# A change to a kernel

A Trainium2 kernel in raw Bass. Each change is traced through the code before it is run; then its result is given, and at the end why.

## The inputs

From the reference program:

~~~python
kernel_name = 'mk_gnn_ffn_d2_gnn_r16_51b405'
~~~

The reference program's inputs, by name, type and shape:

~~~text
x: float32 [6250, 256]
src: int32 [100000]
dst: int32 [100000]
L0_gnn_W1: float32 [256, 256]
L0_gnn_W2: float32 [256, 256]
L0_gnn_b: float32 [256]
L0_ffn_attention_mask: float32 [8, 1, 1, 256]
L0_ffn_wr: float32 [256, 1]
L0_ffn_br: float32 [1]
L0_ffn_w1: float32 [256, 1024]
L0_ffn_b1: float32 [1024]
L0_ffn_w2: float32 [1024, 256]
L0_ffn_b2: float32 [256]
L1_gnn_W: float32 [256, 256]
L1_gnn_att_src: float32 [8, 32]
L1_gnn_att_dst: float32 [8, 32]
L1_gnn_bias: float32 [256]
L1_gnn_W_res: float32 [256, 256]
L1_gnn_ln1_g: float32 [256]
L1_gnn_ln1_b: float32 [256]
L1_gnn_ln2_g: float32 [256]
L1_gnn_ln2_b: float32 [256]
L1_gnn_ffn_w1: float32 [256, 1024]
L1_gnn_ffn_b1: float32 [1024]
L1_gnn_ffn_w2: float32 [1024, 256]
L1_gnn_ffn_b2: float32 [256]
L1_ffn_Wr: float32 [256, 8]
L1_ffn_br: float32 [8]
L1_ffn_W1: float32 [8, 256, 256]
L1_ffn_b1: float32 [8, 256]
L1_ffn_g1: float32 [8, 256]
L1_ffn_be1: float32 [8, 256]
L1_ffn_m1: float32 [8, 256]
L1_ffn_v1: float32 [8, 256]
L1_ffn_W2: float32 [8, 256, 256]
L1_ffn_b2: float32 [8, 256]
L1_ffn_g2: float32 [8, 256]
L1_ffn_be2: float32 [8, 256]
L1_ffn_m2: float32 [8, 256]
L1_ffn_v2: float32 [8, 256]
L1_ffn_Wo: float32 [8, 256, 256]
L1_ffn_bo: float32 [8, 256]
~~~

## The kernel

This version passes the check below. Parts that the changes do not touch are left out, as marked.

~~~python
from collections import namedtuple
from contextlib import ExitStack
import numpy as np
import concourse.bass as bass
from concourse import mybir
F32 = mybir.dt.float32
F32R = mybir.dt.float32r
BF16 = mybir.dt.bfloat16
I32 = mybir.dt.int32
U32 = mybir.dt.uint32
ALU = mybir.AluOpType
ACT = mybir.ActivationFunctionType
AX = mybir.AxisListType
P = 128
# ... lines 15 to 17 left out
D = 256
E = 100000
NG = 784
WN = 96
WU = 12 * P
NW = 66
DEV = 44
NU = 391
NJ = 196
# ... lines 27 to 34 left out
RP = 3
# ... lines 36 to 40 left out
GROUPS = [list(range(4 * g, min(4 * g + 4, NT))) for g in range(13)]
SGROUPS = GROUPS[:11] + [[44, 45], [46, 47], [48]]
HALVES = [tiles[i:i + 2] for tiles in SGROUPS for i in (0, 2) if tiles[i:i + 2]]
LGROUPS = [[0]] + [list(range(4 * g + 1, 4 * g + 5)) for g in range(12)]
# ... lines 45 to 47 left out
LHALF = [LHALF_OF[tiles[0]] for tiles in LGROUPS]
NI = 8 * len(LGROUPS)
# ... lines 50 to 53 left out
RA = 10
RO = 3
# ... lines 56 to 61 left out
class Awaited:
    def __init__(self, eng):
        self.eng, self.seen = eng, {}
    def wait_ge(self, sem, value):
        if self.seen.get(id(sem), 0) < value:
            self.seen[id(sem)] = value
            self.eng.wait_ge(sem, value)
# ... lines 69 to 75 left out
    def done(self, ins):
        self.eng.wait_ge(self.sem, self.mark(ins))
# ... lines 78 to 95 left out
    own.mark(v.scalar_tensor_tensor(out=TA[:, sl], in0=TA[:, sl], scalar=0.25, in1=TA[:, sl],
                                    op0=ALU.mult, op1=ALU.mult))
# ... lines 98 to 101 left out
def window_tiles(w):
    low = max(0, WN * w - DEV)
# ... lines 104 to 165 left out
def prep_pool_weights(po, b, S):
    for n in range(24):
        po.wait_ge(S.w_hi, n + 1)
        po.tensor_tensor(b.MWS[:, n % RS, 1, :], b.MWs[:, n % RS, :], b.MWS[:, n % RS, 0, :].bitcast(F32),
                         ALU.subtract).then_inc(S.w_lo, 1)
def prep_sp(nc, c, b, S, A):
# ... lines 172 to 177 left out
    for i in (0, 2, 4, 6):
        sp.dma_start(c.X[:, 7 * i:7 * i + 7, :], xv[:, 7 * i:7 * i + 7, :]).then_inc(c.x_in[i], 16)
# ... lines 180 to 189 left out
def prep_act(nc, c, b, S, A):
# ... lines 191 to 193 left out
    for i in (1, 3, 5):
        a.dma_start(c.X[:, 7 * i:7 * i + 7, :], xv[:, 7 * i:7 * i + 7, :]).then_inc(c.x_in[i], 16)
# ... lines 196 to 200 left out
def prep_pool(nc, c, b, S, A):
# ... lines 202 to 211 left out
    for i in range(2):
        cols = slice(WU // 2 * i, WU // 2 * i + WU // 2)
        po.tensor_scalar(b.DRB[:, cols], b.DRF[:, cols], b.HB[:, i:i + 1], None, ALU.subtract).then_inc(S.row_rel, 1)
def prep_pe(nc, c, b, S):
    pe, PB = nc.tensor, c.PB
# ... lines 217 to 223 left out
    v, PB = nc.vector, c.PB
    on = Awaited(v)
    own = Own(v, S.dve)
# ... lines 227 to 278 left out
    own.done(v.scalar_tensor_tensor(out=b.DV[:, 1, :], in0=b.DV[:, 1, :], scalar=-1.0, in1=b.DV[:, 1, :], op0=ALU.mult,
                                    op1=ALU.max))
# ... lines 281 to 291 left out
    S = named(nc, c, "prep", "dve iota src_in dst_in ol hist deg degroot var std table tab0_out w_hi w_lo "
                           "rows_in row_num row_rel row_out raw_in0 raw_in1 raw_in2 raw_in3 split_out0 split_out1 split_out2 split_out3")
# ... lines 294 to 300 left out
def general_targets(nc, c, b, G, A):
    dst = b.WIN[:, :, :].rearrange("p a b -> p (a b)")[:, 0:NG]
    nc.sync.dma_start(dst.bitcast(I32), A["dst"]).then_inc(G.row, 16)
    nc.vector.wait_ge(G.row, 16)
    nc.vector.tensor_copy(dst, dst.bitcast(I32)).then_inc(G.sum, 1)
    nc.all_engine_barrier()
    nc.gpsimd.sem_clear(G.row)
# ... lines 308 to 310 left out
def general_source_pool(po, c, b, G, g, row, table):
    po.tensor_copy(b.IX[:, 0:1], c.SRCL[:, bass.ds(g, 1)]).then_inc(G.sum, 1)
    po.wait_ge(G.sum, 1)
    po.indirect_dma_start(row, None, table, bass.IndirectOffsetOnAxis(ap=b.IX[:, 0:1].bitcast(U32), axis=0)).then_inc(G.row, 16)
    po.wait_ge(G.row, 16)
    po.dma_reset()
    po.sem_clear(G.row)
    po.sem_clear(G.sum)
def general_first_dve_tile(v, c, b, G, t):
    v.tensor_scalar(b.OR[:, 0, 0, :], c.iotaf[:, :], b.RL[:, 0:1], None, ALU.is_equal).then_inc(G.onehot, 1)
# ... lines 321 to 325 left out
def general_first_pe_tile(pe, c, b, G):
    pe.wait_ge(G.onehot, 1)
    pe.matmul(c.PB[0][:, 0:257], b.OR[:, 0, 0, :], b.G[:, 0, 0, :], start=True, stop=True).then_inc(G.sum, 1)
def general_first(nc, c, b, G, A):
# ... lines 330 to 334 left out
    with nc.Fori(0, NG) as g:
# ... lines 336 to 338 left out
        with nc.Fori(0, NT) as t:
# ... lines 340 to 342 left out
            nc.gpsimd.sem_clear(G.onehot)
            nc.gpsimd.sem_clear(G.sum)
            nc.all_engine_barrier()
def first_plan(fast, pieces):
# ... lines 347 to 350 left out
    def units():
        waiting = []
        for u in range(NU):
            plan.append(("edges", u))
            plan.extend(waiting)
            waiting.clear()
            flush()
            if u % 6 == 5 or u == NU - 1:
                plan.append(("evac", u // 6))
                waiting.extend(x for t in ready_after(u // 6) for x in (("shift", t), ("tile", t)))
                if waiting:
                    plan.append(waiting.pop(0))
            if u == NU - 1:
                plan.extend(waiting)
# ... lines 365 to 389 left out
    def graph():
# ... lines 391 to 393 left out
        for g, tiles in enumerate(SGROUPS):
            a0, L = tiles[0], len(tiles)
# ... lines 396 to 506 left out
    on = Awaited(po)
# ... lines 508 to 515 left out
def first_pe(nc, c, b, S, plan, pieces):
    pe, PB = nc.tensor, c.PB
    on = Awaited(pe)
    free = {}
    for step, *x in plan:
        if step == "edges":
# ... lines 522 to 524 left out
            on.wait_ge(S.onehot, u + 1)
# ... lines 526 to 530 left out
        elif step == "tile":
            t, = x
            on.wait_ge(S.shift, t + 1)
            on.wait_ge(S.evac, TW[t][-1] + 1)
            if t:
                on.wait_ge(S.sums, t)
# ... lines 537 to 598 left out
def first_dve(nc, c, b, S, plan, pieces, fast):
    v, PB = nc.vector, c.PB
    on = Awaited(v)
    own = Own(v, S.dve)
    ACC, X = c.ACC, c.X
    def onehot(u):
# ... lines 605 to 608 left out
        v.tensor_tensor(b.OR[:, u % 3, :, :], c.iotaf[:, :].unsqueeze(1).to_broadcast([P, 2, P]),
                        c.REL[:, 2 * u:2 * u + 2].unsqueeze(2).to_broadcast([P, 2, P]), ALU.is_equal).then_inc(S.onehot, 1)
    def weights(i):
# ... lines 612 to 614 left out
        v.tensor_tensor(b.FW[1][:, sl], b.FWs[:, i % 2, :], b.FW[0][:, sl].bitcast(F32), ALU.subtract).then_inc(S.w_lo, 1)
# ... lines 616 to 622 left out
    for step, *x in plan:
# ... lines 624 to 628 left out
        elif step == "shift":
# ... lines 630 to 632 left out
            tile_shifts(v, c, b, t).then_inc(S.shift, 1)
        elif step == "inputs":
            k, = x
            f = b.UV[:, k % 2, 1, :]
            if fast:
                on.wait_ge(S.sums, k + 1)
# ... lines 639 to 646 left out
        elif step == "uv_lo":
# ... lines 648 to 651 left out
            v.tensor_tensor(b.UVr[1][:, :], PB[2][:, :], b.UVr[0][:, :].bitcast(F32), ALU.subtract).then_inc(S.uv_lo, 1)
# ... lines 653 to 660 left out
        elif step == "unit":
            g, = x
            tiles = SGROUPS[g]
# ... lines 664 to 671 left out
        elif step == "mom_a":
            g, = x
            tiles = SGROUPS[g]
# ... lines 675 to 678 left out
            moments_a(v, on, c, own, own.n, own.sem, slice(tiles[0], tiles[-1] + 1), b.M1)
# ... lines 680 to 695 left out
        elif step == "turn_rows":
# ... lines 697 to 704 left out
            v.tensor_tensor(halved(b.YT[1][:, r, :], n), halved(PB[2][:, :], n),
                            halved(b.YT[0][:, r, :].bitcast(F32), n), ALU.subtract).then_inc(S.rows_lo, 1)
# ... lines 707 to 716 left out
        elif step == "ht_lo":
# ... lines 718 to 722 left out
            v.tensor_tensor(b.HT[1][:, q % 3, 0:n], b.TF[:, q % 2, 0:n], b.HT[0][:, q % 3, 0:n].bitcast(F32),
                            ALU.subtract).then_inc(S.ht_lo, 1)
# ... lines 725 to 730 left out
def first_act(nc, c, b, S, plan):
    a, PB = nc.scalar, c.PB
    on = Awaited(a)
    for step, *x in plan:
# ... lines 735 to 740 left out
        elif step == "tile":
# ... lines 742 to 744 left out
            a.copy(c.ACC[:, t, :], PB[3][:, 0:256]).then_inc(S.sums, 1)
# ... lines 746 to 790 left out
    S = named(nc, c, "l1", "dve consts w_in0 w_in1 w_lo g_in0 g_in1 g_in2 g_in3 g_in4 g_in5 edge_mm onehot evac shift tile_mm sums uv uv_t uv_hi uv_lo "
                           "uv_mm et emb ssq length var std rows rows_t rows_hi rows_lo wsum hid gelu ht_hi ht_lo "
                           "out_mm taken weight")
# ... lines 794 to 845 left out
    pe, PB = nc.tensor, c.PB
    on = Awaited(pe)
    on.wait_ge(S.part, 1)
    pe.matmul(PB[0][:, 0:1], c.onesm[:, :], b.CN[:, :], start=True, stop=True).then_inc(S.total, 1)
    for i, (low, n) in enumerate(DIGITS):
# ... lines 851 to 856 left out
def select_dve(nc, c, b, S):
    v, PB = nc.vector, c.PB
    on = Awaited(v)
    own = Own(v, S.dve)
# ... lines 861 to 874 left out
    for i, (low, n) in enumerate(DIGITS):
# ... lines 876 to 879 left out
        v.tensor_reduce(b.CNS[:, 0:n], b.GES[:, 0:n, :], AX.X, ALU.add).then_inc(S.part, 1)
# ... lines 881 to 890 left out
    v.tensor_reduce(b.CN[:, :], b.GT[:, :], AX.X, ALU.add).then_inc(S.part, 1)
# ... lines 892 to 904 left out
    S = named(nc, c, "sel", "dve part total")
# ... lines 906 to 945 left out
    for g, tiles in enumerate(GROUPS):
# ... lines 947 to 955 left out
def attend_sp(nc, c, b, S, A, plan, pieces):
# ... lines 957 to 966 left out
    for step, *x in plan:
# ... lines 968 to 977 left out
        elif step == "table":
# ... lines 979 to 984 left out
            sp.dma_start(xdv[:, t[0]:t[-1] + 1, :], c.X[:, t[0]:t[-1] + 1, :]).then_inc(S.xd_out, 16)
# ... lines 986 to 994 left out
def attend_pool(nc, c, b, S, plan):
    po = nc.gpsimd
    on = Awaited(po)
    on.wait_ge(S.consts, 128)
    for step, *x in plan:
        if step == "rows":
            g, = x
            on.wait_ge(S.rows, g + 1)
            for k in GROUPS[g]:
                po.tensor_tensor(c.X[:, k, :], c.X[:, k, :], b.fbe[:, :], ALU.add).then_inc(S.bias, 1)
def attend_pe(nc, c, b, S, plan):
    pe, PB = nc.tensor, c.PB
    on = Awaited(pe)
# ... lines 1008 to 1046 left out
def attend_act(nc, c, b, S, plan):
    a, PB = nc.scalar, c.PB
    on = Awaited(a)
# ... lines 1050 to 1086 left out
    a.activation(b.NS12[:, :, 8:16], b.AD[:, :, 0:8], ACT.Exp, scale=0.2).then_inc(S.ns, 1)
    on.wait_ge(S.nd, 1)
    a.activation(b.ND[:, :, :], b.ND[:, :, :], ACT.Exp).then_inc(S.nd_exp, 1)
    on.wait_ge(S.nd_exp, 1)
    a.copy(b.NDS[:, :, 0:16], b.ND[:, :, :]).then_inc(S.nd_exp, 1)
def attend_dve(nc, c, b, S, plan, pieces):
    v, PB = nc.vector, c.PB
    on = Awaited(v)
    own = Own(v, S.dve)
    ACC, X = c.ACC, c.X
# ... lines 1097 to 1104 left out
    for src, cs in ((b.WW, slice(0, 272)), (b.WR, slice(272, 528))):
        own.done(v.tensor_copy(b.WE2[0][:, :, cs], src[:, :, :]))
        v.tensor_tensor(b.WE2[1][:, :, cs], src[:, :, :], b.WE2[0][:, :, cs].bitcast(F32),
                        ALU.subtract).then_inc(S.we, 1)
    for step, *x in plan:
        if step == "update":
            g, = x
            tiles = GROUPS[g]
# ... lines 1113 to 1132 left out
        elif step == "rows":
# ... lines 1134 to 1136 left out
            for i, k in enumerate(GROUPS[g]):
                ins = norm(v, b.Zt[:, i, :], X[:, k, :], k, c.MEAN, b.R12)
            ins.then_inc(S.rows, 1)
            if g < len(pieces):
# ... lines 1141 to 1143 left out
                v.tensor_tensor(c.GW[1][:, sl], b.GWs[:, g % 2, :], c.GW[0][:, sl].bitcast(F32),
                                ALU.subtract).then_inc(S.w_lo, 1)
        elif step == "turn_rows":
            g, = x
            r, n = g % 2, P * len(GROUPS[g])
            for k in range(2):
# ... lines 1150 to 1152 left out
                v.tensor_tensor(b.ZT[1][:, r, k, 0:n], b.TZ[:, k, 0:n], b.ZT[0][:, r, k, 0:n].bitcast(F32),
                                ALU.subtract).then_inc(S.z_lo, 1)
# ... lines 1155 to 1162 left out
    v.tensor_reduce(b.GM[:, :], b.AD[:, :, 0:8].rearrange("p t h -> p h t"), AX.X, ALU.max).then_inc(S.top, 1)
    on.wait_ge(S.top_mm, 1)
    own.done(v.tensor_reduce(b.GR[:, :], PB[0][0:8, 0:P], AX.X, ALU.max))
# ... lines 1166 to 1168 left out
    gb = b.GB[:, :].unsqueeze(1).to_broadcast([P, NT, 8])
    v.tensor_tensor(b.AD[:, :, 0:8], b.AD[:, :, 0:8], gb, ALU.subtract).then_inc(S.em, 1)
    own.done(v.tensor_tensor(b.AD[:, :, 8:16], b.AD[:, :, 8:16], gb, ALU.add))
    own.done(v.scalar_tensor_tensor(out=b.LK[:, :, :], in0=b.AD[:, :, 8:16], scalar=0.2, in1=b.AD[:, :, 8:16],
                                    op0=ALU.mult, op1=ALU.max))
    own.done(v.tensor_tensor(b.ND[:, :, 0:8], b.AD[:, :, 8:16], b.LK[:, :, :], ALU.subtract))
    v.scalar_tensor_tensor(out=b.ND[:, :, 8:16], in0=b.AD[:, :, 8:16], scalar=0.2, in1=b.LK[:, :, :],
                           op0=ALU.mult, op1=ALU.subtract).then_inc(S.nd, 1)
# ... lines 1177 to 1180 left out
    v.tensor_tensor(b.NDS[:, :, 16:32], b.ND[:, :, :], b.NDS[:, :, 0:16].bitcast(F32), ALU.subtract).then_inc(S.nd_lo, 1)
# ... lines 1182 to 1185 left out
    S = named(nc, c, "att", "dve consts atb w_t w_t_out wa_mm wa we w_in0 w_in1 w_lo var std rows z_t z_out z_hi z_lo prod "
                            "bias xd_out h_out a_out res res_out0 res_out1 tab1_out top top_mm em ns nd nd_exp nd_lo nd_out")
# ... lines 1188 to 1198 left out
def row_in(S, j):
    return (S.row_in0, S.row_in1, S.row_in2)[j % RO]
def unit_of(group):
    return min(group // 4, NJ - 1)
def slot_in(S, t):
    return (S.self_in0, S.self_in1, S.self_in2, S.self_in3)[t % 4]
def x_slot(t):
    return (t + 3) % RX
def stored(S, g):
    return (S.stored0, S.stored1, S.stored2)[g % 3]
def piece_in(S, q):
    return (S.mw_in0, S.mw_in1, S.mw_in2, S.mw_in3, S.mw_in4, S.mw_in5)[q % RQ]
def edge_stream(fast):
    out, parts, g = [], [], 0
    if not fast:
        return [[(("fetch_self", t), 0.1) for t in tiles] for tiles in LGROUPS]
    waiting = []
    def put(tok, cost):
        nonlocal out, g
        out.append((tok, cost))
        if tok[0] == "add":
            t = tok[1]
            if t + 2 < NT:
                out.append((("fetch_self", t + 2), 0.0))
            if t + 1 < NT:
                out.append((("self", t + 1), 0.4))
            if t == LGROUPS[g][-1]:
                parts.append(out)
# ... lines 1227 to 1270 stand in the diff
    tiles, h = LGROUPS[g], LHALF[g]
    nh = (len(tiles) + 1) // 2
    yield ("fetch_x", g), 0.0, ()
    yield ("shares", g), 0.5, ()
    for i, k in enumerate(tiles):
        yield ("node", g, i, k), 1.4, ()
        if k + 2 < NT:
            yield ("residual", k + 2), 0.0, ()
    yield ("mom_a", g), 0.8, ()
    yield ("mom_b", g), 2.0, ()
    yield ("mom_c", g), 0.5, ()
    yield ("rows", h), 1.2, ()
    yield ("turn_rows", h), 3.0, (("rows_lo", h),)
    for z in range(8 * nh + 1):
        hh, m = divmod(z, 8)
        if z < 8 * nh:
            yield ("hidden", h + hh, m), 0.8, (("ht_lo", h + hh, m),)
        if z:
            yield ("output", h + (z - 1) // 8, (z - 1) % 8), 0.8, ((("taken", h + hh - 1),) if m == 0 else ())
        if hh == 0 and nh == 2 and m == 3:
            yield ("rows", h + 1), 0.4, ()
        if hh == 0 and nh == 2 and m == 5:
            yield ("turn_rows", h + 1), 0.5, (("rows_lo", h + 1),)
# ... lines 1294 to 1301 stand in the diff
        p = parts[min(it // 8, len(LGROUPS) - 1)]
        old, new = it >= 1, it < NI
        def layer(i, l, m):
            p.append((("layer", i, l, m), 1.5, (("h_lo", i, l, m),)))
# ... lines 1306 to 1324 stand in the diff
    edges, experts = edge_stream(fast), expert_stream()
    late_nodes, late_experts = [], []
    def behind(late):
        def put(item):
            step, *x = item[0]
            for n, (age, follower) in enumerate(late):
                late[n] = (age + 1, follower)
            due = [n for n, (age, follower) in enumerate(late) if age > 1 or needed_by(step, x, follower)]
            if due:
                plan.extend(follower for age, follower in late[:due[-1] + 1])
                del late[:due[-1] + 1]
            plan.append(item[0])
            late.extend((0, follower) for follower in item[2])
        return put
    for s in range(len(LGROUPS) + 2):
        lists = [
            [(x, c, ()) for x, c in edges[s]] if s < len(edges) else [],
            list(node_stream(s - 1)) if 1 <= s <= len(LGROUPS) else [],
            experts[s - 2] if s >= 2 else [],
        ]
        put = (lambda item: plan.append(item[0]), behind(late_nodes), behind(late_experts))
        whole = [sum(c for _, c, _ in x) + 1e-9 for x in lists]
        done, at = [0.0, 0.0, 0.0], [0, 0, 0]
        while any(at[i] < len(lists[i]) for i in range(3)):
            i = min((i for i in range(3) if at[i] < len(lists[i])), key=lambda i: done[i] / whole[i])
            item = lists[i][at[i]]
            put[i](item)
            done[i] += item[1]
            at[i] += 1
        plan.extend(follower for age, follower in late_nodes)
        late_nodes.clear()
        if s == 0:
            plan.append(("constants",))
    return with_weights(plan)
def needed_by(step, x, late):
    if step == "layer":
        return x[1] == 1 and late[:3] == ("h_lo", x[0], 0)
    if step == "products":
        return late[:3] == ("h_lo", x[0], 1) or late[0] == "out_add"
    if step == "store":
        return late[0] == "out_add"
    if step == "hidden":
        return late == ("rows_lo", x[0]) or late[0] == "ht_lo" and 8 * late[1] + late[2] <= 8 * x[0] + x[1] - 2
    if step == "output":
# ... lines 1369 to 1374 stand in the diff
    for n, (step, *x) in enumerate(plan):
        if step == "layer" and x[2] == 0:
            uses.append((n, 3 * (x[0] % 8) + x[1], (x[0], x[1])))
        elif step == "products" and x[1] == 0:
            uses.append((n, 3 * (x[0] % 8) + 2, (x[0], 2)))
    at, early = {}, plan.index(("constants",))
    for q, (n, piece, key) in enumerate(uses):
        at.setdefault(uses[q - RQ + 1][0] if q >= RQ - 1 else early, []).append(("weights", q, piece, key))
    out = []
    for n, x in enumerate(plan):
        out.extend(at.get(n, ()))
        out.append(x)
    return out
def rounds_of(plan):
    bank, turn = {}, 0
    for step, *x in plan:
        keys = []
        if step in ("turn_rows", "hidden", "layer"):
            keys = [(step, *x)]
        elif step == "prepare":
            g, s = x
            if s == 1:
                keys = [("prepare", g, 1, 0), ("prepare", g, 1, 1)]
            elif s in (2, 4) or s in (5, 6) and LGROUPS[g][2 * (s - 5):2 * (s - 5) + 2]:
                keys = [("prepare", g, s)]
# ... lines 1400 to 1405 left out
def added_counts():
    n, at = 0, {}
    for it in range(NI):
        for h in range(2):
            for i in range(len(LGROUPS[it // 8][2 * h:2 * h + 2])):
# ... lines 1411 to 1414 left out
def last_added(it):
    tiles = LGROUPS[it // 8]
    return ADDED[it, (len(tiles) - 1) // 2, (len(tiles) - 1) % 2]
def last_alloc(nc, sb):
    b = Bag()
    b.MW = sb("MW", [P, RQ, 2, 512], F32R)
    b.XR = sb("XR", [P, RX, D])
# ... lines 1422 to 1426 left out
    b.ROW = sb("ROW", [P, RO, 512], BF16)
# ... lines 1428 to 1443 left out
    b.brr = sb("brr", [P, 8])
# ... lines 1445 to 1450 left out
    b.YMT = [sb("YTMh", [P, 2, 2, 512], F32R), sb("YTMl", [P, 2, 2, 512], F32R)]
# ... lines 1452 to 1454 left out
    b.LG = sb("LG", [P, 4, 8])
    b.LM = sb("LM", [P, 4])
# ... lines 1457 to 1471 left out
def general_second_weights(v, c, b, G):
    row, fac = b.G[:, 0, :], b.G[:, 1, 0:32]
    own = Own(v, G.step)
# ... lines 1475 to 1479 left out
def general_second_dve_tile(v, c, b, G, t):
    v.tensor_scalar(b.OR[:, :], c.iotaf[:, :], b.RL[:, 0:1], None, ALU.is_equal).then_inc(G.onehot, 1)
# ... lines 1482 to 1487 left out
def general_second_pe_tile(pe, c, b, G):
    pe.wait_ge(G.onehot, 1)
    pe.matmul(c.PB[0][:, 0:264], b.OR[:, :], b.WG[:, :], start=True, stop=True).then_inc(G.sum, 1)
def general_second_factors_pool(po, c, b, G):
    po.wait_ge(G.onehot, 1)
    po.indirect_dma_start(b.G[:, 1, 0:32], None, c.ndt, bass.IndirectOffsetOnAxis(
        ap=b.IX[:, 1:2].bitcast(U32), axis=0)).then_inc(G.row, 16)
    po.wait_ge(G.row, 16)
    po.dma_reset()
    po.sem_clear(G.row)
    po.sem_clear(G.onehot)
def general_second(nc, c, G, A):
# ... lines 1500 to 1509 left out
    with nc.Fori(0, NG) as g:
        general_source_pool(nc.gpsimd, c, b, G, g, b.G[:, 0, :], c.tab1)
        own = Own(v, G.step)
        own.done(v.tensor_copy(b.RL[:, 0:1], dst[:, bass.ds(g, 1)]))
        own.done(v.tensor_scalar(b.RL[:, 1:2], b.RL[:, 0:1], float(NP - 1), None, ALU.min))
        v.tensor_copy(b.IX[:, 1:2], b.RL[:, 1:2]).then_inc(G.onehot, 1)
# ... lines 1516 to 1523 left out
        with nc.Fori(0, NT) as t:
# ... lines 1525 to 1527 left out
            nc.gpsimd.sem_clear(G.onehot)
# ... lines 1529 to 1534 left out
def last_sp(nc, c, b, S, A, plan, fast, out):
    sp = nc.sync
    on = Awaited(sp)
# ... lines 1538 to 1541 left out
    for step, *x in plan:
# ... lines 1543 to 1555 left out
        elif step == "row":
            j, = x
            if j >= RO:
                on.wait_ge(S.rowhot, j - RO + 1)
            sp.dma_start(b.ROW[:, j % RO, :], c.relrow[j // 3, 512 * (j % 3):512 * (j % 3) + 512].partition_broadcast(P)).then_inc(
# ... lines 1561 to 1566 left out
        elif step == "fetch_x":
            g, = x
            t, n = LGROUPS[g][0], len(LGROUPS[g])
            for old in range(g):
                if any(x_slot(k) in [x_slot(q) for q in LGROUPS[g]] for k in LGROUPS[old]):
                    on.wait_ge(stored(S, old), 16 * (old // 3 + 1))
            at = x_slot(t)
            sp.dma_start(b.XR[:, at:at + n, :], xdv[:, t:t + n, :]).then_inc(S.x_in0 if g % 2 == 0 else S.x_in1, 16)
# ... lines 1575 to 1584 left out
        elif step == "store":
# ... lines 1586 to 1589 left out
            sp.dma_start(out[P * t:P * (t + full), :].rearrange("(t p) d -> p t d", p=P),
                         b.XR[:, at:at + full, :]).then_inc(stored(S, g), 16)
            if full < n:
                sp.dma_start(out[P * (NT - 1):N, :], b.XR[0:N - P * (NT - 1), at + full, :]).then_inc(S.stored_end, 16)
# ... lines 1594 to 1596 left out
def piece_read(on, S, it, l):
    if l == 0:
        on.wait_ge(S.h1_mm, 2 * it + 2)
# ... lines 1600 to 1609 left out
    on = Awaited(po)
# ... lines 1611 to 1616 left out
def last_pe(nc, c, b, S, plan):
    pe, PB = nc.tensor, c.PB
    on = Awaited(pe)
    free, bank_of, slot_of = {}, rounds_of(plan), piece_slots(plan)
    tiles_done, factors = 0, 0
# ... lines 1622 to 1628 left out
    for step, *x in plan:
        if step == "sum":
            j, = x
            if j < NJ:
                w, first, last = j // 3, j % 3 == 0, j % 3 == 2 or j == NJ - 1
                on.wait_ge(S.onehot, j + 1)
# ... lines 1635 to 1643 left out
        elif step == "factors":
# ... lines 1645 to 1648 left out
            if tiles_done:
                on.wait_ge(S.sums, tiles_done)
# ... lines 1651 to 1656 left out
            factors = i + 1
        elif step == "tile":
            t, = x
            on.wait_ge(S.shift, t + 1)
            on.wait_ge(S.evac, TW[t][-1] + 1)
            on.wait_ge(S.factor, factors)
            if t:
                on.wait_ge(S.sums, t)
# ... lines 1665 to 1708 left out
        elif step == "prepare":
            g, s = x
            tiles = LGROUPS[g]
            L, r = len(tiles), g % 2
            if s == 1:
                on.wait_ge(S.xrows, g + 1)
# ... lines 1715 to 1721 left out
            elif s == 2:
                to = bank_of[step, g, 2]
                on.wait_ge(S.router, 1)
                on.wait_ge(S.xrows_lo, 2 * g + 2)
# ... lines 1726 to 1733 left out
                ins.then_inc(S.logit_mm, 1)
# ... lines 1735 to 1743 left out
            elif s in (5, 6) and tiles[2 * (s - 5):2 * (s - 5) + 2]:
# ... lines 1745 to 1748 left out
                for i, k in list(enumerate(tiles))[2 * (s - 5):2 * (s - 5) + 2]:
                    o = D * (i % 2)
                    pe.matmul(PB[to][:, o:o + D], b.WTr[:, P * i:P * i + P], b.BO3[:, :], start=True,
                              stop=True).then_inc(S.bo_mm, 1)
                free[to] = (S.bo_add, k + 1)
        elif step == "layer":
# ... lines 1755 to 1759 left out
            for k in range(2):
                if l == 0:
                    on.wait_ge(S.xrows_lo, 2 * g + 2)
# ... lines 1763 to 1765 left out
                ins = three(pe, PB[to][:, 0:n], lambda p: b.MW[:, q, p, w:w + P],
                            (lambda p: b.YMT[p][:, r, k, 0:n]) if l == 0 else (lambda p: b.H[0][p][:, k, 0:n]),
                            k == 0, k == 1)
            ins.then_inc(S.h2_mm if l else S.h1_mm, 1)
            free[to] = (S.h2_relu if l else S.h1_relu, 2 * it + m + 1)
        elif step == "products":
            it, h = x
            g, e = divmod(it, 8)
            tiles = LGROUPS[g][2 * h:2 * h + 2]
            q, to = weights(it, 2), OUTS[h]
            bank(to)
            for i, k in enumerate(tiles):
                for kk in range(2):
                    on.wait_ge(S.h2_lo, 2 * it + kk + 1)
                    w, o = 256 * kk, P * (2 * h + i)
                    ins = three(pe, PB[to][:, D * i:D * i + D], lambda p: b.H[1][p][:, kk, o:o + P],
                                lambda p: b.MW[:, q, p, w:w + D], i == 0 and kk == 0, k == tiles[-1] and kk == 1)
            ins.then_inc(S.out_mm, 1)
            free[to] = (S.out_add, ADDED[it, h, len(tiles) - 1])
def last_act(nc, c, b, S, plan):
    a, PB = nc.scalar, c.PB
    on = Awaited(a)
    bank_of = rounds_of(plan)
    for step, *x in plan:
# ... lines 1790 to 1796 left out
        elif step == "weigh":
# ... lines 1798 to 1802 left out
        elif step == "evac":
            w, = x
            on.wait_ge(S.edge_mm, min(3 * w + 3, NJ))
# ... lines 1806 to 1808 left out
        elif step == "mom_b":
            g, = x
            sl = slice(LGROUPS[g][0], LGROUPS[g][-1] + 1)
            on.wait_ge(S.var, g + 1)
            a.activation(c.TMPC[:, sl], c.TMPA[:, sl], ACT.Sqrt).then_inc(S.std, 1)
        elif step == "mom2_b":
            g, = x
            sl = slice(LGROUPS[g][0], LGROUPS[g][-1] + 1)
            on.wait_ge(S.xvar, g + 1)
            a.activation(c.TMPC[:, sl], c.TMPA[:, sl], ACT.Sqrt).then_inc(S.xstd, 1)
        elif step == "turn_rows":
            h, = x
            n, r, of = P * len(LHALVES[h]), h % 2, bank_of[step, h]
# ... lines 1822 to 1833 left out
        elif step == "hidden":
            h, m = x
            n, q, of = P * len(LHALVES[h]), 8 * h + m, bank_of[step, h, m]
            on.wait_ge(S.hid, q + 1)
            if q >= 2:
                on.wait_ge(S.ht_lo, q - 1)
            a.activation(b.TF[:, q % 2, 0:n], PB[of][:, 0:n], ACT.Gelu_apprx_tanh,
                         bias=b.fb1[:, m:m + 1]).then_inc(S.gelu, 1)
            on.wait_ge(S.gelu, q + 1)
            if q >= 3:
                on.wait_ge(S.out_ffn, q - 2)
            a.copy(b.HT[0][:, q % 3, 0:n], b.TF[:, q % 2, 0:n]).then_inc(S.ht_hi, 1)
        elif step == "prepare":
            g, s = x
            L, r, n = len(LGROUPS[g]), g % 2, P * len(LGROUPS[g])
            if s == 1:
                for k in range(2):
                    on.wait_ge(S.xrows_t, 2 * g + k + 1)
# ... lines 1852 to 1865 stand in the diff
            n, of, q = P * len(LGROUPS[g]), bank_of[step, it, l, m], 2 * e + m
            relu = S.h2_relu if l else S.h1_relu
            on.wait_ge(S.h2_mm if l else S.h1_mm, 2 * it + m + 1)
            if l == 1:
                on.wait_ge(S.h1_lo, 2 * it + m + 1)
            elif it:
                on.wait_ge(S.h2_lo, 2 * (it - 1) + m + 1)
            a.activation(b.TM[:, m, 0:n], PB[of][:, 0:n], ACT.Relu, bias=b.BIA[:, l, q:q + 1],
                         scale=b.SCL[:, l, q:q + 1]).then_inc(relu, 1)
            on.wait_ge(relu, 2 * it + m + 1)
            if it:
                hidden_read(on, S, it - 1, l)
            a.copy(b.H[l][0][:, m, 0:n], b.TM[:, m, 0:n]).then_inc(S.h2_hi if l else S.h1_hi, 1)
def hidden_read(on, S, it, l):
    if l == 0:
        on.wait_ge(S.h2_mm, 2 * it + 2)
    else:
        output_done(on, S, it)
def last_dve_consts(v, on, own, c, b, S):
    on.wait_ge(S.consts, 144)
    for l in range(2):
# ... lines 1887 to 1891 left out
        own.done(v.tensor_tensor(b_, b_, m_, ALU.subtract))
# ... lines 1893 to 1895 left out
    raw, high, low = b.TM[0:24, 0, 0:D], b.TM[0:24, 0, D:2 * D], b.TM[0:24, 1, 0:D]
# ... lines 1897 to 1899 left out
    own.done(v.tensor_tensor(low, raw, high, ALU.subtract))
    own.done(v.tensor_scalar(low, low, b.bom[:, 1:2], None, ALU.mult))
    own.done(v.scalar_tensor_tensor(out=b.BO3[:, :], in0=high, scalar=b.bom[:, 0:1], in1=low, op0=ALU.mult, op1=ALU.add))
    wr = b.WRs[:, :].rearrange("p (k n) -> p k n", k=2)
    own.done(v.tensor_copy(b.WRr[:, :, 0, :], wr))
    v.tensor_tensor(b.WRr[:, :, 1, :], wr, b.WRr[:, :, 0, :].bitcast(F32), ALU.subtract).then_inc(S.router, 1)
def last_dve(nc, c, b, S, plan, fast):
    v, PB = nc.vector, c.PB
    on = Awaited(v)
    own = Own(v, S.dve)
    AR, XR = b.AR, b.XR
    bank_of = rounds_of(plan)
    def onehot(j):
        if j >= 2:
            on.wait_ge(S.edge_mm, j - 1)
        v.tensor_tensor(b.OR2[:, j % 2, :, :], c.iotaf[:, :].unsqueeze(1).to_broadcast([P, 4, P]),
                        c.REL[:, 4 * j:4 * j + 4].unsqueeze(2).to_broadcast([P, 4, P]), ALU.is_equal).then_inc(S.onehot, 1)
    def rowhot(j):
        on.wait_ge(row_in(S, j), 16 * (j // RO + 1))
        if j >= 2:
            on.wait_ge(S.nd_mm, j - 1)
        v.tensor_scalar(b.OT[:, j % 2, :], b.ROW[:, j % RO, :], c.pmod[:, 0:1], None,
                        ALU.is_equal).then_inc(S.rowhot, 1)
    for step, *x in plan:
# ... lines 1924 to 1927 left out
        elif step == "onehot":
            onehot(*x)
# ... lines 1930 to 1939 left out
        elif step == "weigh":
            j, = x
            on.wait_ge(own.sem, weights_done)
            row = b.G[:, j % RP, :, 0:256].rearrange("p u (h d) -> p u h d", h=8)
            v.tensor_tensor(row, row, b.G[:, j % RP, :, 256:264].unsqueeze(3).to_broadcast([P, 4, 8, 32]),
                            ALU.mult).then_inc(S.product, 1)
        elif step == "low":
# ... lines 1947 to 1949 left out
            v.tensor_tensor(b.WG[1][:, j % 2, :, :], b.G[:, j % RP, :, 0:264], b.WG[0][:, j % 2, :, :].bitcast(F32),
                            ALU.subtract).then_inc(S.weighed, 1)
        elif step == "self":
# ... lines 1953 to 1955 left out
            v.tensor_tensor(hk, hk, c.DEN[:, t, :].unsqueeze(2).to_broadcast([P, 8, 32]), ALU.mult).then_inc(S.weighed_self, 1)
        elif step == "shift":
# ... lines 1958 to 1960 left out
            tile_shifts(v, c, b, t).then_inc(S.shift, 1)
        elif step == "add":
# ... lines 1963 to 1966 left out
            v.tensor_tensor(c.DEN[:, t, :], c.DEN[:, t, :], PB[1][:, 256:264], ALU.add).then_inc(S.sums, 1)
        elif step == "shares":
            g, = x
            t = LGROUPS[g]
            if fast:
                on.wait_ge(S.sums, t[-1] + 1)
# ... lines 1973 to 1979 left out
        elif step == "node":
            g, i, k = x
            row = AR[:, k % RA, :]
            hk = row.rearrange("p (h d) -> p h d", h=8)
            on.wait_ge(own.sem, shares_done)
            own.done(v.tensor_tensor(hk, hk, b.RD[:, i, :].unsqueeze(2).to_broadcast([P, 8, 32]), ALU.mult))
            on.wait_ge(S.res_in0 if k % 2 == 0 else S.res_in1, 16 * (k // 2 + 1))
            v.tensor_tensor(row, row, b.RI[:, k % 2, :], ALU.add).then_inc(S.res_add, 1)
            on.wait_ge(S.res_add, k + 1)
            own.mark(v.bn_stats(c.ST[:, k, :], row))
            stats_done = own.n
        elif step in ("mom_a", "mom2_a"):
            g, = x
            moments_a(v, on, c, own, stats_done, own.sem, slice(LGROUPS[g][0], LGROUPS[g][-1] + 1), c.MEAN)
        elif step in ("mom_b", "mom2_b"):
            g, = x
            moments_b(v, on, c, own, slice(LGROUPS[g][0], LGROUPS[g][-1] + 1)).then_inc(S.var if step == "mom_b" else S.xvar, 1)
        elif step in ("mom_c", "mom2_c"):
            g, = x
            sl = slice(LGROUPS[g][0], LGROUPS[g][-1] + 1)
            on.wait_ge(S.std if step == "mom_c" else S.xstd, g + 1)
            own.done(v.reciprocal(c.RSTD[:, sl], c.TMPC[:, sl]))
        elif step == "rows":
# ... lines 2003 to 2005 left out
            for i, k in enumerate(LHALVES[h]):
                ins = norm(v, b.Yt[:, i, :], AR[:, k % RA, :], k, c.MEAN, c.RSTD)
            ins.then_inc(S.rows, 1)
        elif step == "rows_lo":
# ... lines 2010 to 2014 left out
            v.tensor_tensor(halved(b.YT[1][:, r, :], n), halved(b.TY[:, :], n),
                            halved(b.YT[0][:, r, :].bitcast(F32), n), ALU.subtract).then_inc(S.rows_lo, 1)
        elif step == "ht_lo":
# ... lines 2018 to 2022 left out
            v.tensor_tensor(b.HT[1][:, q % 3, 0:n], b.TF[:, q % 2, 0:n], b.HT[0][:, q % 3, 0:n].bitcast(F32),
                            ALU.subtract).then_inc(S.ht_lo, 1)
        elif step == "taken":
            h, = x
            g = LGROUP_OF[LHALVES[h][0]]
            on.wait_ge(S.out_ffn, 8 * h + 8)
            on.wait_ge(S.x_in0 if g % 2 == 0 else S.x_in1, 16 * (g // 2 + 1))
            for i, k in enumerate(LHALVES[h]):
                ins = v.tensor_tensor(XR[:, x_slot(k), :], PB[5][:, D * i:D * i + D], XR[:, x_slot(k), :], ALU.add)
            ins.then_inc(S.taken, 1)
            on.wait_ge(S.taken, h + 1)
            for k in LHALVES[h]:
                ins = v.bn_stats(c.ST[:, k, :], XR[:, x_slot(k), :])
            own.mark(ins)
            stats_done = own.n
        elif step == "prepare":
            g, s = x
            tiles = LGROUPS[g]
            L, r, n = len(tiles), g % 2, P * len(tiles)
            lg = b.LG[:, 0:L, :]
            if s == 0:
                if g:
                    on.wait_ge(S.xrows_t, 2 * g)
# ... lines 2046 to 2067 stand in the diff
                own.done(v.tensor_reduce(b.LM[:, 0:L], lg, AX.X, ALU.add))
                own.done(v.reciprocal(b.LM[:, 0:L], b.LM[:, 0:L]))
                if g >= 2:
                    on.wait_ge(S.out_add, last_added(8 * (g - 2) + 7))
                v.tensor_tensor(b.WE[:, r, 0:L, :], lg, b.LM[:, 0:L].unsqueeze(2).to_broadcast([P, L, 8]),
                                ALU.mult).then_inc(S.share, 1)
                on.wait_ge(S.share, g + 1)
                if g:
                    on.wait_ge(S.share_t, g)
                W3 = b.W3[:, 0:L, :]
                own.done(v.tensor_copy(W3.rearrange("p l (a e) -> p l a e", e=8)[:, :, 0:3:2, :],
# ... lines 2079 to 2092 stand in the diff
            on.wait_ge(S.h2_hi if l else S.h1_hi, 2 * it + m + 1)
            if it:
                hidden_read(on, S, it - 1, l)
            v.tensor_tensor(b.H[l][1][:, m, 0:n], b.TM[:, m, 0:n], b.H[l][0][:, m, 0:n].bitcast(F32),
                            ALU.subtract).then_inc(S.h2_lo if l else S.h1_lo, 1)
        elif step == "out_add":
            it, h = x
            g, e = divmod(it, 8)
            for i, k in enumerate(LGROUPS[g][2 * h:2 * h + 2]):
                on.wait_ge(S.out_mm, products_upto(it) - (len(LGROUPS[g]) > 2 and h == 0))
                on.wait_ge(S.share, g + 1)
                if e == 0:
                    on.wait_ge(S.bo_add, k + 1)
                else:
                    on.wait_ge(S.out_add, ADDED[it - 1, h, i])
                v.scalar_tensor_tensor(out=XR[:, x_slot(k), :], in0=PB[OUTS[h]][:, D * i:D * i + D],
                                       scalar=b.WE[:, g % 2, 2 * h + i, e:e + 1], in1=XR[:, x_slot(k), :],
                                       op0=ALU.mult, op1=ALU.add).then_inc(S.out_add, 1)
def last_consts_sp(sp, b, S, A):
# ... lines 2112 to 2117 left out
    sp.dma_start(b.brr[:, :], A["L1_ffn_br"].partition_broadcast(P)).then_inc(S.consts, 16)
    for i in range(3):
        sp.dma_start(b.TM[8 * i:8 * i + 8, 0, 0:D], A["L1_ffn_bo"]).then_inc(S.consts, 16)
def last_layers(nc, c, A, out):
    S = named(nc, c, "last", "dve consts g_in0 g_in1 g_in2 g_in3 g_in4 g_in5 nd_in0 nd_in1 nd_in2 nd_in3 nd_in4 nd_in5 nd_in6 nd_in7 row_in0 row_in1 row_in2 onehot rowhot "
                             "nd_mm factor product high weighed edge_mm evac shift tile_mm sums self_in0 self_in1 self_in2 self_in3 "
                             "weighed_self x_in0 x_in1 res_in0 res_in1 res_add var std rows rows_t rows_out rows_hi rows_lo "
                             "hid gelu ht_hi ht_lo out_ffn taken xvar xstd bn_var bn_std affine router xrows xrows_t "
                             "xrows_hi xrows_lo logit_mm logit centred expd share share_t share_out bo_mm bo_add "
                             "mw_in0 mw_in1 mw_in2 mw_in3 mw_in4 mw_in5 h1_mm h2_mm h1_relu h2_relu h1_hi h2_hi h1_lo "
                             "h2_lo out_mm out_add shared stored0 stored1 stored2 stored_end")
    G = named(nc, c, "lastg", "row onehot sum step own out")
# ... lines 2130 to 2153 left out
def program(nc, A, out):
# ... lines 2155 to 2158 left out
    top, rows, late = ExitStack(), ExitStack(), ExitStack()
# ... lines 2160 to 2182 left out
    c.PB = [ctx.enter_context(nc.psum_tensor(f"PB{i}", [P, 512], F32)) for i in range(8)]
# ... lines 2184 to 2192 left out
    c.X = space(rows)("X", [P, NT, D])
# ... lines 2194 to 2245 left out
~~~

## The check

Each version is built for the chip and then run in the instruction-level simulator with its race detector on. The run must end, and the outputs must be finite and agree with the reference within bounds. A version can fail by a data race, a semaphore race, a deadlock, NaN or inf, wrong values, a read of memory that it has not written, or a refusal by the build. The simulator fills memory that was never written with NaN and refuses most reads of bytes that still belong to an earlier tile.

## Change 1, to the kernel above

~~~diff
--- before.py
+++ after.py
@@ -1227,44 +1227,47 @@
                 out, g = [], g + 1
     for t in range(2):
         put(("fetch_self", t), 0.0)
-    for j in range(RO - 1):
+    for j in range(RO):
         put(("row", j), 0.0)
     for w in range(4):
         put(("window", w), 0.0)
     put(("rowhot", 0), 0.0)
+    put(("row", RO), 0.0)
     put(("self", 0), 0.0)
+    put(("factors", 0), 0.6)
     for i in range(NJ + 1):
-        late = []
         if i < NJ:
-            put(("factors", i), 0.6)
-            put(("onehot", i), 0.7)
-        if i:
-            put(("low", i - 1), 1.2)
-        if i < NJ:
-            if i + RO - 1 < NJ:
-                put(("row", i + RO - 1), 0.0)
             if i % 3 == 0:
                 for w in (2 * (i // 3) + 4, 2 * (i // 3) + 5):
                     if w < NV:
                         put(("window", w), 0.0)
             put(("weight", i), 0.4)
+            put(("weigh", i), 1.2)
+        late = waiting[:1]
+        for t in late:
+            put(("tile", t), 1.3)
+        del waiting[:1]
+        if i < NJ:
+            put(("onehot", i), 0.7)
         if i:
             put(("sum", i - 1), 1.2)
             if i % 3 == 0 or i == NJ:
                 w = (i - 1) // 3
                 put(("evac", w), 0.3)
                 waiting.extend(ready_after(w))
-        for t in waiting[:1] if i < NJ else waiting:
-            put(("shift", t), 1.0)
-            put(("tile", t), 1.3)
-            late.append(t)
-        del waiting[:len(late)]
+        for t in late:
+            put(("add", t), 0.6)
         if i + 1 < NJ:
             put(("rowhot", i + 1), 0.5)
+            if i + 1 + RO < NJ:
+                put(("row", i + 1 + RO), 0.0)
+            put(("factors", i + 1), 0.6)
         if i < NJ:
-            put(("weigh", i), 1.2)
-        for t in late:
-            put(("add", t), 0.6)
+            put(("low", i), 1.2)
+    for t in waiting:
+        put(("shift", t), 1.0)
+        put(("tile", t), 1.3)
+        put(("add", t), 0.6)
     parts[-1].extend(out)
     return parts
 def node_stream(g):
@@ -1294,8 +1297,9 @@
     yield ("mom2_a", g), 0.8, ()
     yield ("mom2_b", g), 2.0, ()
     yield ("mom2_c", g), 0.5, ()
-    for s, cost in enumerate((1.7, 2.5, 2.5, 0.8, 1.5, 1.0, 1.0)):
-        yield ("prepare", g, s), cost, ()
+    late = {1: (("xrows_lo", g),), 2: (("logit", g),), 5: (("bo_add", g, 5),), 6: (("bo_add", g, 6),)}
+    for s, cost in enumerate((1.7, 2.5, 1.5, 1.2, 1.5, 1.0, 1.0)):
+        yield ("prepare", g, s), cost, late.get(s, ())
 def expert_stream():
     parts = [[] for _ in LGROUPS]
     for it in range(NI + 1):
@@ -1306,19 +1310,17 @@
         def output(i, hh):
             if LGROUPS[i // 8][2 * hh:2 * hh + 2]:
                 p.append((("products", i, hh), 1.5, (("out_add", i, hh),)))
-        if old:
-            layer(it - 1, 1, 0)
-            layer(it - 1, 1, 1)
         if new:
             layer(it, 0, 0)
+            layer(it, 0, 1)
         if old:
             output(it - 1, 0)
-        if new:
-            layer(it, 0, 1)
-        if old:
             output(it - 1, 1)
         if old and (it - 1) % 8 == 7:
             p.append((("store", (it - 1) // 8), 0.0, ()))
+        if new:
+            layer(it, 1, 0)
+            layer(it, 1, 1)
     return parts
 def last_plan(fast):
     plan = [("residual", 0), ("residual", 1)]
@@ -1369,6 +1371,8 @@
         return late == ("ht_lo", *x) or late == ("rows_lo", x[0]) or late[0] == "taken" and late[1] < x[0]
     if step in ("turn_rows", "rows"):
         return late[0] == "rows_lo"
+    if step == "prepare":
+        return late[0] == "xrows_lo" and x[1] >= 2 or late[0] == "logit" and x[1] >= 3
     return step in ("mom2_a", "fetch_x") and late[0] in ("taken", "ht_lo")
 def with_weights(plan):
     uses = []
@@ -1852,14 +1856,16 @@
                     if g >= 2:
                         on.wait_ge(S.h1_mm, 2 * (8 * (g - 2) + 7) + 2)
                     a.copy(b.YMT[0][:, r, k, 0:n], PB[bank_of[step, g, 1, k]][:, 0:n]).then_inc(S.xrows_hi, 1)
-            elif s == 2:
-                on.wait_ge(S.centred, g + 1)
-                a.activation(b.LG[:, 0:L, :], b.LG[:, 0:L, :], ACT.Exp).then_inc(S.expd, 1)
             elif s == 4:
                 on.wait_ge(S.share_t, g + 1)
                 if g:
                     on.wait_ge(S.bo_mm, LGROUPS[g - 1][-1] + 1)
                 a.copy(b.WTr[:, 0:n], PB[bank_of[step, g, 4]][0:24, 0:n]).then_inc(S.share_out, 1)
+        elif step == "logit":
+            g, = x
+            L = len(LGROUPS[g])
+            on.wait_ge(S.centred, g + 1)
+            a.activation(b.LG[:, 0:L, :], b.LG[:, 0:L, :], ACT.Exp).then_inc(S.expd, 1)
         elif step == "layer":
             it, l, m = x
             g, e = divmod(it, 8)
@@ -2046,22 +2052,6 @@
                 for i, k in enumerate(tiles):
                     ins = norm(v, b.YM[:, i, :], XR[:, x_slot(k), :], k, c.MEAN, c.RSTD)
                 ins.then_inc(S.xrows, 1)
-            elif s == 1:
-                for k in range(2):
-                    on.wait_ge(S.xrows_hi, 2 * g + k + 1)
-                    if g >= 2:
-                        on.wait_ge(S.h1_mm, 2 * (8 * (g - 2) + 7) + 2)
-                    v.tensor_tensor(b.YMT[1][:, r, k, 0:n], PB[bank_of[step, g, 1, k]][:, 0:n],
-                                    b.YMT[0][:, r, k, 0:n].bitcast(F32), ALU.subtract).then_inc(S.xrows_lo, 1)
-            elif s == 2:
-                on.wait_ge(S.logit_mm, g + 1)
-                sums = PB[bank_of[step, g, 2]][:, 0:16 * L].rearrange("p (i e) -> p i e", e=16)
-                own.done(v.tensor_tensor(lg, sums[:, :, 0:8], b.brr[:, :].unsqueeze(1).to_broadcast([P, L, 8]), ALU.add))
-                v.tensor_tensor(lg, sums[:, :, 8:16], lg, ALU.add).then_inc(S.logit, 1)
-                on.wait_ge(S.logit, g + 1)
-                own.done(v.tensor_reduce(b.LM[:, 0:L], lg, AX.X, ALU.max))
-                v.tensor_tensor(lg, lg, b.LM[:, 0:L].unsqueeze(2).to_broadcast([P, L, 8]),
-                                ALU.subtract).then_inc(S.centred, 1)
             elif s == 3:
                 on.wait_ge(S.expd, g + 1)
                 on.wait_ge(S.centred, g + 1)
@@ -2079,14 +2069,35 @@
                                        b.WE[:, r, 0:L, :].unsqueeze(2).to_broadcast([P, L, 2, 8])))
                 v.tensor_tensor(W3[:, :, 8:16], b.WE[:, r, 0:L, :], W3[:, :, 0:8].bitcast(F32),
                                 ALU.subtract).then_inc(S.shared, 1)
-            elif s in (5, 6):
-                on.wait_ge(S.xrows, g + 1)
-                pair = list(enumerate(tiles))[2 * (s - 5):2 * (s - 5) + 2]
-                for i, k in pair:
-                    on.wait_ge(S.bo_mm, pair[-1][1] + 1)
-                    o = D * (i % 2)
-                    v.tensor_tensor(XR[:, x_slot(k), :], PB[bank_of[step, g, s]][:, o:o + D], XR[:, x_slot(k), :],
-                                    ALU.add).then_inc(S.bo_add, 1)
+        elif step == "xrows_lo":
+            g, = x
+            r, n = g % 2, P * len(LGROUPS[g])
+            for k in range(2):
+                on.wait_ge(S.xrows_hi, 2 * g + k + 1)
+                if g >= 2:
+                    on.wait_ge(S.h1_mm, 2 * (8 * (g - 2) + 7) + 2)
+                v.tensor_tensor(b.YMT[1][:, r, k, 0:n], PB[bank_of["prepare", g, 1, k]][:, 0:n],
+                                b.YMT[0][:, r, k, 0:n].bitcast(F32), ALU.subtract).then_inc(S.xrows_lo, 1)
+        elif step == "logit":
+            g, = x
+            L = len(LGROUPS[g])
+            lg = b.LG[:, 0:L, :]
+            on.wait_ge(S.logit_mm, g + 1)
+            sums = PB[bank_of["prepare", g, 2]][:, 0:16 * L].rearrange("p (i e) -> p i e", e=16)
+            own.done(v.tensor_tensor(lg, sums[:, :, 0:8], b.brr[:, :].unsqueeze(1).to_broadcast([P, L, 8]), ALU.add))
+            v.tensor_tensor(lg, sums[:, :, 8:16], lg, ALU.add).then_inc(S.logit, 1)
+            on.wait_ge(S.logit, g + 1)
+            own.done(v.tensor_reduce(b.LM[:, 0:L], lg, AX.X, ALU.max))
+            v.tensor_tensor(lg, lg, b.LM[:, 0:L].unsqueeze(2).to_broadcast([P, L, 8]), ALU.subtract).then_inc(S.centred, 1)
+        elif step == "bo_add":
+            g, s = x
+            on.wait_ge(S.xrows, g + 1)
+            pair = list(enumerate(LGROUPS[g]))[2 * (s - 5):2 * (s - 5) + 2]
+            for i, k in pair:
+                on.wait_ge(S.bo_mm, pair[-1][1] + 1)
+                o = D * (i % 2)
+                v.tensor_tensor(XR[:, x_slot(k), :], PB[bank_of["prepare", g, s]][:, o:o + D], XR[:, x_slot(k), :],
+                                ALU.add).then_inc(S.bo_add, 1)
         elif step == "h_lo":
             it, l, m = x
             n = P * len(LGROUPS[it // 8])
~~~

### Trace

1. The diff, hunk by hunk.
- `edge_stream`, prologue: three `row` loads instead of two, then `("row", RO)` after `("rowhot", 0)`, and `("factors", 0)` before the loop. Touches b.ROW, S.row_in0..2, S.rowhot, S.nd_mm.
- `edge_stream`, loop: `weigh` moves ahead of `onehot` and `sum`. `tile` moves ahead of `onehot`. `add` follows `sum`/`evac`. `factors` and `row` run one trip ahead. `low` uses index i at the end of the trip. The `shift` token now stands only in a loop after the main loop. Touches b.G, b.WG, b.OR2, PB[1], PB[2], b.AR, c.DEN, S.shift, S.tile_mm, S.sums.
- `node_stream`: `prepare` 1, 2, 5 and 6 get followers `xrows_lo`, `logit`, `bo_add`.
- `expert_stream`: layer (it,0,*) first, then outputs of it-1, the store, then layer (it,1,*).
- `needed_by`: a rule for `prepare`.
- `last_act`: the Exp moves from `prepare` 2 to `logit`.
- `last_dve`: `prepare` bodies 1, 2, 5 and 6 move to `xrows_lo`, `logit`, `bo_add`.

2. Row ring. Rows 0, 1 and 2 fill slots 0, 1 and 2 with no wait, since `if j >= RO` is false. Row 3 waits `on.wait_ge(S.rowhot, 3 - 3 + 1)` = 1 and goes to slot 0, after `rowhot(0)` has read it. `rowhot(0)` waits row_in0 >= 16, and row 3 is issued only after that wait was met, so one transfer at a time runs on row_in0. In trip i, `row` i+4 follows `rowhot` i+1 and waits rowhot >= i+2. Middle trip i=100: row 104, slot 2, waits 102; that slot's earlier occupant is row 101, read by rowhot 101, the 102nd increment. The last is i+4 = 195 at i=191. Rows 0..195 each appear once. The ring is closed by the rowhot wait.

3. Factors. `factors` 0 stands before the loop and `factors` i+1 in trips 0..194, giving 0..195. On PE it follows `sum` i-1 in trip i. The DVE `rowhot(i+1)` waits `on.wait_ge(S.nd_mm, i)` for j>=2, which needs factors 0..i-1; these stand earlier in the plan. No cycle arises there. The bank wait inside `factors` is partly left out.

4. Sum and low. In trip i, PE runs `sum` i-1; `low` i-1 ran at the end of trip i-1 and `onehot` i-1 in the same trip. `onehot(i)` waits `on.wait_ge(S.edge_mm, j - 1)` = i-1, i.e. sums 0..i-2, the last of which belongs to trip i-1. That order is satisfiable as long as PE is not stopped before its `sum`.

5. Is a `shift` issued for each tile? In the old loop every tile got `put(("shift", t), 1.0)` directly before `put(("tile", t), 1.3)`. In the new main loop the tile part reads `late = waiting[:1]`, `put(("tile", t), 1.3)`, `del waiting[:1]`, and later `put(("add", t), 0.6)`. No `shift` is among them. The only `shift` is in `for t in waiting:` after the loop, for tiles that were never taken out of `waiting`. The helper `put` adds only `fetch_self` and `self` on an `add`. `last_plan` interleaves existing tokens, and `with_weights` adds only `weights` tokens. Nothing printed supplies the missing ones.

6. Who increments S.shift? In `last_dve`, `elif step == "shift":` ends with `tile_shifts(v, c, b, t).then_inc(S.shift, 1)`. The bag S of `last_layers` is named anew under "last", separate from the "l1" bag, whose own shift counts belong to `first_dve`. Some lines of `last_dve` are left out, but they are unchanged from a version with a `shift` token per tile. An unseen increment on `tile` there is not something to assume.

7. Who waits? In `last_pe`, `elif step == "tile":` starts with `on.wait_ge(S.shift, t + 1)`. `Awaited.wait_ge` emits the wait because nothing has been seen before. For tile 0 that is S.shift >= 1.

8. Hand run on the fast path. Trips 0..2: no evacuated window, `waiting` is empty. Trip 3: `sum` 2, `evac` 0, `waiting.extend(ready_after(0))`. If tile 0 needs window 1 (96-node windows against 128-node tiles), it enters at trip 6 with `evac` 1 and its `tile` token comes in trip 7; if not, trip 4. Call that trip i. PE reaches `tile` 0 and waits S.shift >= 1 with S.shift = 0. Only a DVE step after trip 196 could raise it.

9. Can DVE get to that late shift? PE queue order puts `tile` 0 before `sum` i-1. DVE continues with `onehot(i)`, whose wait edge_mm >= i-1 is met. Next comes `add` 0, whose waits are left out. Even if it did not stop there, `onehot(i+1)` waits edge_mm >= i, which needs `sum` i-1 from PE, standing behind its shift wait. So DVE cannot pass trip i+1, and the first `shift` token lies far beyond. PE waits on DVE and DVE waits on PE.

10. Would it end if DVE did reach the tail? The tail's `waiting` holds only the last few of 49 tiles, so S.shift would get only a few increments, far short of the t + 1 that late tiles ask for. The wait stays unmet that way as well.

11. Does the non-fast path avoid it? `if not fast:` returns before this loop, so that plan holds no `tile` token at all. The fast plan, carried by all the edge machinery, is the one that contains the fault.

12. Followers. `xrows_lo` before `prepare` s>=2: `needed_by` forces it. `logit` before `prepare` s>=3: forced likewise, so `expd` gets raised before the DVE wait in `prepare` 3. ACT handles `logit` with the same `centred` wait. `bo_add` reads `bank_of["prepare", g, s]`, with PE marking `free[to] = (S.bo_add, k + 1)`. Stage-end flushing places `late_nodes` before the next stage's experts.

13. Expert order. `layer(it, 1, m)` comes after `layer(it, 0, m)`, and `needed_by` for layer 1 forces ("h_lo", it, 0). `products` it-1 follows layer (it-1,1) of the previous round, with its h_lo forced. `b.TM` for layer 0 of `it` waits h2_lo of it-1 on ACT; that follower is aged out or stands before `products`. If layer (it,0,0) comes directly behind layer (it-1,1,1), ACT waits for h2_lo at 2(it-1)+1, while DVE's h_lo stands a step or two later and waits only on h2_hi of it-1. No cycle is seen there.

14. Weighing. The row, factor, sum and follower orders examined hold on the printed lines. The fault met first is the tile 0 wait on S.shift, in an early trip of the last layers. It is certain on every schedule because its increment is never placed before it, and DVE cannot reach the later `shift` while PE is stopped there. The forecast is a deadlock between PE and DVE.

Verdict before the run: it deadlocks (chance of passing: 3 in 100).

### Result

The version deadlocked.

~~~text
DeadlockException: Deadlock detected!
simulate(): machine quiescent with 7 timeline(s) still parked — deadlock:
  Core 0: DVE waits for PE, PE waits for DVE.
  The program has branches, so an instruction said to be still to come may never run.
  Core 0: DVE is stuck at I-48220 (EventSemaphore, just before kernel.py:1972): last_tile_mm (Sem171) is 0 and must be >= 1. PE I-30386 (Matmult, kernel.py:1670) would add 1, but comes 2 instructions after I-30384, where PE is stuck; 48 more instructions would add to it.
  Core 0: PE is stuck at I-30384 (EventSemaphore, just before kernel.py:1670): last_shift (Sem170) is 0 and must be >= 1. DVE I-54613 (TensorScalarPtr, kernel.py:420) would add 1, but comes 3802 instructions after I-48220, where DVE is stuck.
  Core 0: PL is stuck at I-24905 (RegisterMove, just before kernel.py:1619): last_weighed (Sem167) is 7 and must be >= 8. DVE I-48267 (TensorTensor, kernel.py:1956) would add 1, but comes 27 instructions after I-48220, where DVE is stuck; 188 more instructions would add to it.
  Core 0: SP is stuck at I-27497 (DMACopy, kernel.py:1564): last_rowhot (Sem162) is 8 and must be >= 9. DVE I-48262 (TensorScalarPtr, kernel.py:1927) would add 1, but comes 24 instructions after I-48220, where DVE is stuck; 187 more instructions would add to it.
  Core 0: ACT is stuck at I-43737 (Activation, kernel.py:1799): last_bn_var (Sem198) is 0 and must be >= 1. DVE I-48226 (TensorScalarPtr, kernel.py:1894) would add 1, but comes 4 instructions after I-48220, where DVE is stuck; 3 more instructions would add to it.
~~~

## Trying a fix

Step 5 found it: `late = waiting[:1]` emits `tile` with no `shift`. Step 9 gives the circle: PE needs `last_shift` >= 1 while DVE, in `add` 0, needs `last_tile_mm` >= 1. The repair puts each tile's `shift` before its `tile`; the tail loop already does.

~~~diff
--- before.py
+++ after.py
@@ -1246,4 +1246,5 @@
         late = waiting[:1]
         for t in late:
+            put(("shift", t), 1.0)
             put(("tile", t), 1.3)
         del waiting[:1]
~~~

Each tile now gets one `shift` ahead of its `tile` and `add`, in rising order, so S.shift reaches t + 1. By then earlier trips have issued the window's `evac` and the previous `add`. Unprinted waits in `shift` and `factors`, and bank sharing between the new followers and the experts, could still hide a second fault. The printed orders show none, so a pass is more likely than not. Chance of passing: 80 in 100.

The patched version passed the check.

The run confirms that a `shift` before each in-loop `tile` ends the deadlock in the simulator; the patched version was not run on a chip. The patch cures the fault by supplying the missing steps, and gives up no part of the change. The unprinted waits that the forecast feared hid no second fault. That wait's line is left out, but the message places it: kernel.py:1972 is line 1966 of the printed kernel, six lines lower through the diff, and lies in the `add` branch. With last_tile_mm at 0 and 1 asked for, that is `add` 0. The tail loop needs no mending.

## Why change 1 failed

A wait needs an increment that can be reached: the step that raises the semaphore must stand in the plan where its engine can get to it while the waiting engine is stopped. This comes from the code, where `last_pe` waits and `last_dve` increments. Before the change, `shift` stood directly before `tile` in the same loop body. The Trainium skill's page on debugging hangs names unsatisfiable semaphore waits as a cause of hangs, so a chip would hang too (not run).

The trace in hindsight. The forecast was right, by the right cause; steps 5 to 9 decided it and hold. Step 13 has a false clause: it says that `h_lo` waits only on h2_hi, but the printed `h_lo` body also has `if it:` with `hidden_read(on, S, it - 1, l)`. The patched version has that wait too, so it plays no part in the stop. Read as later than `layer` (it,0,0), its "a step or two later" is wrong as well: the age rule of `behind` places `h_lo` (it-1,1,0) before that step. Step 1 is wrong on `row`, which moves two trips ahead, not one: trip i issued row i+2 before the change and issues row i+4 after it.

Step 8 left trip 7 or trip 4 open. The message settles trip 7: last_weighed is 7 (`low` 0 to 6 done) and last_rowhot is 8 (`rowhot` 0 to 7 done). Step 9 left open whether DVE would stop before `onehot(i+1)`; the message shows it stopped on last_tile_mm, in `add` 0. Step 10 spoke of "the last few of 49 tiles"; the message names a single instruction that would raise last_shift, so the tail raises it once, and the step's conclusion stands. The row arithmetic of step 2 agrees with SP's wait for 9: row 11 gives 11 - 3 + 1. Step 6 set aside left-out lines of `last_dve`; last_shift at 0 bears it out. Steps 12 and 13 rested partly on left-out lines, and the patched version passed with the same orders.

To carry over. When a generated plan's loop is rewritten, check for each step that waits on a semaphore that the step which increments it is still put where its engine can reach it while the waiting engine is stopped, and not only in the tail loop.
